# A change to a kernel

A Trainium2 kernel in Tile. Each change is traced through the code before it is run; then its result is given, and at the end why.

## The inputs

From the reference program:

~~~python
kernel_name = 'mk_adaln_d2_jaxref_r8_c3ef0d'
~~~

The reference program's inputs, by name, type and shape:

~~~text
L0_attn_x: float32 [8, 512, 128]
L0_attn_Wqkv: float32 [128, 384]
L0_attn_bqkv: float32 [384]
L0_attn_Wout: float32 [128, 128]
L0_attn_bout: float32 [128]
L0_ffn_w_gate: float32 [352, 128]
L0_ffn_w_up: float32 [352, 128]
L0_ffn_w_down: float32 [128, 352]
L0_c: float32 [8, 128]
L0_wmod: float32 [128, 768]
L1_attn_w_qkv: float32 [384, 128]
L1_attn_b_qkv: float32 [384]
L1_attn_w1_write: float32 [64, 128]
L1_attn_w2_write: float32 [64, 128]
L1_attn_w1_read: float32 [64, 128]
L1_attn_w2_read: float32 [64, 128]
L1_attn_w_out: float32 [128, 128]
L1_attn_b_out: float32 [128]
L1_attn_decay_logits: float32 [16]
L1_attn_bias_scale: float32 [16]
L1_ffn_w1_w: float32 [512, 128]
L1_ffn_w1_s: float32 [512]
L1_ffn_w2_w: float32 [512, 128]
L1_ffn_w2_s: float32 [512]
L1_ffn_h1_w: float32 [512, 512]
L1_ffn_h1_s: float32 [512]
L1_ffn_h2_w: float32 [512, 512]
L1_ffn_h2_s: float32 [512]
L1_ffn_w3_w: float32 [128, 512]
L1_ffn_w3_s: float32 [128]
L1_c: float32 [8, 128]
L1_wmod: float32 [128, 768]
~~~

## The kernel

This version passes the check below. Parts that the changes do not touch are left out, as marked.

~~~python
from contextlib import ExitStack
import numpy as np
import concourse.bass as bass
import concourse.tile as tile
from concourse import mybir
from concourse._compat import with_exitstack
from concourse.masks import make_identity
F32 = mybir.dt.float32
BF16 = mybir.dt.bfloat16
AF = mybir.ActivationFunctionType
ALU = mybir.AluOpType
AX = mybir.AxisListType
PSUM = bass.MemoryType.PSUM
P = 128
B, T, D = 8, 512, 128
NT = T // P
FF0, CH0 = 352, 88
NC0 = FF0 // CH0
FF1 = 512
NC1 = FF1 // P
H, DH, NL = 16, 8, 6
VW = DH + 1
NG = H // 4
KR = DH + NL
NEG = -1.0e30
@with_exitstack
def kernel_body(ctx: ExitStack, tc: tile.TileContext, a: dict, out: bass.AP):
# ... lines 28 to 43 stand in the diff
        return t
    def load_rows(name, n, pool=const):
        return load(name, [P, n], a[name].partition_broadcast(P), nc.scalar, pool)
    X = const.tile([P, B * NT, D], F32, name="X")
    def load_x(b):
        nc.sync.dma_start(
            out=X[:, b * NT : (b + 1) * NT, :],
# ... lines 51 to 57 stand in the diff
    setup = tc.tile_pool(name="setup", bufs=1)
    sp = setup.__enter__()
    cT0 = load("c0T", [P, B], eng=nc.scalar, pool=sp)
    cT1 = load("c1T", [P, B], eng=nc.scalar, pool=sp)
    wmod0 = load("wmod0", [P, 6 * D], eng=nc.scalar, pool=sp)
    wmod1 = load("wmod1", [P, 6 * D], eng=nc.scalar, pool=sp)
    wqkv0 = load("wqkv0", [P, 3 * D], eng=nc.scalar, pool=c0)
    for b in range(1, 4):
        load_x(b)
    bqk0 = load("bqk0", [P, 2], eng=nc.scalar, pool=c0)
    bv0 = load_rows("bv0", D, c0)
    wout0 = load("wout0", [P, D], eng=nc.scalar, pool=c0)
    bout0 = load_rows("bout0", D, c0)
    for b in range(4, B):
        load_x(b)
    wg_raw = load(
        "w_gate", [CH0, NC0, D], a["w_gate"].rearrange("(c p) k -> p c k", p=CH0), pool=c0
    )
    wu_raw = load("w_up", [CH0, NC0, D], a["w_up"].rearrange("(c p) k -> p c k", p=CH0), pool=c0)
    wd_raw = load("w_down", [D, FF0], pool=c0)
    wA = load("wA", [P, 3 * D])
    wB = load("wB", [P, 192])
    wC = load("wC", [P, 64])
    bA = load_rows("bA", 3 * D)
    wo1 = load("wo1", [P, D])
    bo1 = load_rows("bo1", D)
    dec = const.tile([P, H + NG], F32, name="dec")
    nc.scalar.dma_start(out=dec[:, 0:H], in_=a["decay"].partition_broadcast(P))
    nc.scalar.dma_start(out=dec[:, H : H + NG], in_=a["decay_cols"])
    bsc = load_rows("bias_scale", H)
    rowsgn = load("rowsgn", [P, 3])
    w1 = load("w1", [P, FF1])
    w2 = load("w2", [P, FF1])
    scl = load("scl", [P, 4, NC1])
    h1 = load("h1", [P, NC1, FF1], a["h1"].rearrange("(k p) o -> p k o", p=P))
    h2 = load("h2", [P, NC1, FF1], a["h2"].rearrange("(k p) o -> p k o", p=P))
    w3 = load("w3", [P, NC1, D], a["w3"].rearrange("(k p) o -> p k o", p=P))
    w3s = load_rows("w3s", D)
    ident = const.tile([P, P], F32, name="ident")
    make_identity(nc, ident)
    eps = const.tile([P, 1], F32, name="eps")
    nc.gpsimd.memset(eps, 1.0e-5)
    def ln_stats(tag, half):
        n = B * NT // 2
        st = stat.tile([P, n, 6], F32, tag="st", name=f"st_{tag}_{half}")
        mv = stat.tile([P, n, 2], F32, tag="mv", bufs=4, name=f"mv_{tag}_{half}")
        for i in range(n):
            nc.vector.bn_stats(st[:, i, :], X[:, half * n + i, :])
            nc.vector.bn_aggr(mv[:, i, :], st[:, i, :])
        sd = stat.tile([P, n], F32, tag="sd", name=f"sd_{tag}_{half}")
        nc.scalar.activation(sd, mv[:, :, 1], AF.Sqrt, bias=eps[:, 0:1])
        rstd = stat.tile([P, n], F32, tag="rstd", bufs=4, name=f"rstd_{tag}_{half}")
        nc.vector.reciprocal(rstd, sd)
        return mv, rstd
    def ln_norm(pool, tag, stats, b):
        mv, rstd = stats[b // (B // 2)]
# ... lines 114 to 121 stand in the diff
            )
        return n
    def transposed(src, name):
        pt = tp(name)
        for t in range(NT):
            nc.tensor.transpose(pt[:, t * P : (t + 1) * P], src[:, t, :], ident)
        return pt
    stats = [ln_stats("a0", 0), ln_stats("a0", 1)]
    modT = []
    modb = []
    for l, (cT, wmod, chunks) in enumerate(
        ((cT0, wmod0, (2, 3, 4, 5)), (cT1, wmod1, (2, 5)))
    ):
        sc = sp.tile([P, B], F32, name=f"sc{l}")
        nc.scalar.activation(sc, cT, AF.Silu)
        scb = sp.tile([P, B, P], F32, name=f"scb{l}")
        nc.vector.tensor_copy(scb, sc.unsqueeze(2).to_broadcast([P, B, P]))
        pm = mm(f"modT{l}")
        for j in range(6):
            nc.tensor.matmul(
                pm[:, j * B : (j + 1) * B], lhsT=wmod[:, j * D : (j + 1) * D], rhs=sc,
                start=True, stop=True,
            )
        mt = const.tile([P, 6, B], F32, name=f"mt{l}")
        nc.vector.tensor_copy(mt.rearrange("p j b -> p (j b)"), pm[:, : 6 * B])
        for j in (1, 4):
            nc.vector.tensor_scalar_add(mt[:, j, :], mt[:, j, :], 1.0)
        modT.append(mt)
        nch = len(chunks)
        mb = (const if l else c0).tile([P, B, nch, D], F32, name=f"mb{l}")
        for b in range(B):
            pb = mm(f"modb{l}_{b}")
            for i, j in enumerate(chunks):
                nc.tensor.matmul(
                    pb[:, i * D : (i + 1) * D], lhsT=scb[:, b, :],
                    rhs=wmod[:, j * D : (j + 1) * D], start=True, stop=True,
                )
            nc.scalar.copy(mb[:, b].rearrange("p j d -> p (j d)"), pb[:, : nch * D])
        for i in (0, nch - 1):
            g = mb[:, :, i, :]
            ga = sp.tile([P, B, D], F32, tag="ga", name=f"ga{l}_{i}")
            gs = sp.tile([P, B, D], F32, tag="gs", name=f"gs{l}_{i}")
            nc.vector.scalar_tensor_tensor(ga, g, -1.0, g, ALU.mult, ALU.max)
            nc.vector.tensor_scalar_max(ga, ga, 0.25)
            nc.vector.tensor_scalar(gs, g, 0.0, 2.0, ALU.is_ge, ALU.mult)
            nc.vector.scalar_tensor_tensor(g, gs, -1.0, ga, ALU.add, ALU.mult)
        if l == 0:
            nc.vector.tensor_scalar_add(mb[:, :, 2, :], mb[:, :, 2, :], 1.0)
        modb.append(mb)
    setup.__exit__(None, None, None)
    def rows(ap, n):
        return ap.unsqueeze(1).to_broadcast([ap.shape[0], n, D])
    def add_gated_bias(pool, b, gate, bias):
        gb = pool.tile([P, D], F32, tag="gbias", name=f"gbias_{b}")
        nc.gpsimd.tensor_mul(gb, gate, bias)
        xb = X[:, b * NT : (b + 1) * NT, :]
        nc.gpsimd.tensor_add(xb, xb, rows(gb, NT))
    def fp4(pool, src, np_, n, name):
        nb = n // 16
        def t(tag, shape):
            return pool.tile([P, *shape], F32, tag=f"q_{tag}_{n}", name=f"q_{tag}_{name}")[:np_]
        blocks = src.rearrange("p (g k) -> p g k", k=16)
        amax = t("amax", [nb])
        nc.vector.tensor_reduce(amax, blocks, AX.X, ALU.max, apply_absolute_value=True)
        scale = t("scale", [nb])
        nc.vector.tensor_scalar(scale, amax, 1.0 / 6.0, 1e-12, ALU.mult, ALU.max)
        rs = t("rs", [nb])
        nc.vector.reciprocal(rs, scale)
        nc.vector.tensor_scalar_mul(rs, rs, 1.0 - 2.0 ** -24)
        def over(v):
            return v.unsqueeze(2).to_broadcast([np_, nb, 16])
        xn = t("xn", [n])
        nc.gpsimd.tensor_mul(xn.rearrange("p (g k) -> p g k", k=16), blocks, over(rs))
        big = pool.tile([P, n], BF16, tag=f"q_big_{n}", name=f"q_big_{name}")[:np_]
        nc.scalar.activation(big, xn, AF.Abs, scale=2.0 ** 22)
# ... lines 197 to 200 left out
        nc.vector.tensor_mul(xn.rearrange("p (g k) -> p g k", k=16),
                             lv.rearrange("p (g k) -> p g k", k=16), over(scale))
        return xn
    def attention0(pool, b, stats):
        xb = X[:, b * NT : (b + 1) * NT, :]
        n = ln_norm(pool, "a0", stats, b)
        ga = modb[0][:, b, 0, :]
        add_gated_bias(pool, b, ga, bout0)
        wo = pool.tile([P, D], F32, tag="wo", name=f"wo0_{b}")
        nc.gpsimd.tensor_mul(wo, wout0, ga)
        pt = transposed(n, f"n0T_{b}")
        hT = pool.tile([P, T], F32, tag="hT", name=f"hT0_{b}")
        nc.scalar.activation(
            hT, pt, AF.Identity, bias=modT[0][:, 0, b : b + 1], scale=modT[0][:, 1, b : b + 1]
        )
        qT = pool.tile([P, T], F32, tag="qT", name=f"qT_{b}")
        kT = pool.tile([P, T], F32, tag="kT", name=f"kT_{b}")
        pq = mm(f"pq_{b}")
        nc.tensor.matmul(pq, lhsT=wqkv0[:, 0:D], rhs=hT, start=True, stop=True)
        nc.vector.tensor_scalar(qT, pq, bqk0[:, 0:1], D ** -0.5, ALU.add, ALU.mult)
        pk = mm(f"pk_{b}")
        nc.tensor.matmul(pk, lhsT=wqkv0[:, D : 2 * D], rhs=hT, start=True, stop=True)
        nc.scalar.activation(kT, pk, AF.Identity, bias=bqk0[:, 1:2])
        v = pool.tile([P, NT, D], F32, tag="v", name=f"v_{b}")
        pv = mm(f"pv_{b}")
        for t in range(NT):
            nc.tensor.matmul(
                pv[:, t * P : (t + 1) * P], lhsT=hT[:, t * P : (t + 1) * P],
# ... lines 229 to 231 left out
        pT = pool.tile([P, NT, T], F32, tag="pT", name=f"pT_{b}")
        nm = pool.tile([P, NT], F32, tag="nm", name=f"nm_{b}")
        sums = pool.tile([P, NT], F32, tag="sums", name=f"sums_{b}")
        for t in range(NT):
            s = mm(f"s_{b}_{t}")
            nc.tensor.matmul(s, lhsT=qT[:, t * P : (t + 1) * P], rhs=kT, start=True, stop=True)
            nc.vector.tensor_reduce(nm[:, t : t + 1], s, AX.X, ALU.max, negate=True)
            pr = pool.tile([P, T], F32, tag="pr", bufs=3, name=f"pr_{b}_{t}")
            nc.scalar.activation(
                pr, s, AF.Exp, bias=nm[:, t : t + 1], accum_out=sums[:, t : t + 1]
            )
            pt = tp(f"prT_{b}_{t}")
            for k in range(NT):
                nc.tensor.transpose(pt[:, k * P : (k + 1) * P], pr[:, k * P : (k + 1) * P], ident)
            nc.vector.tensor_copy(
                pT[:, :, t * P : (t + 1) * P], pt.rearrange("p (k q) -> p k q", q=P)
# ... lines 248 to 250 left out
        po = acc(f"po_{b}")
        for k in range(NT):
            nc.tensor.matmul(po, lhsT=v[:, k, :], rhs=pT[:, k, :], start=(k == 0), stop=(k == NT - 1))
        oT = pool.tile([P, T], F32, tag="oT", name=f"oT_{b}")
        nc.scalar.copy(oT, po)
        py = acc(f"py_{b}")
        for t in range(NT):
            nc.tensor.matmul(
                py[:, t * P : (t + 1) * P], lhsT=oT[:, t * P : (t + 1) * P], rhs=wo,
                start=True, stop=True,
            )
        for t in range(NT):
            nc.vector.scalar_tensor_tensor(
                xb[:, t, :], py[:, t * P : (t + 1) * P], rs[:, t : t + 1], xb[:, t, :],
                ALU.mult, ALU.add,
            )
    nstats = []
    with tc.tile_pool(name="p_a0", bufs=2) as pool:
        for b in range(B):
            attention0(pool, b, stats)
            if b % (B // 2) == B // 2 - 1:
                nstats.append(ln_stats("f0", b // (B // 2)))
    stats = nstats
    def ffn0(pool, b, stats, wgT, wuT, wdT):
        xb = X[:, b * NT : (b + 1) * NT, :]
        n = ln_norm(pool, "f0", stats, b)
# ... lines 277 to 281 left out
        pt = transposed(q.rearrange("p (t d) -> p t d", d=D), f"q0T_{b}")
        hT = pool.tile([P, T], F32, tag="hT", name=f"hqT_{b}")
        nc.scalar.copy(hT, pt)
        y = pool.tile([P, NT, FF0], F32, tag="y", name=f"y_{b}")
        for t in range(NT):
            pg, pu = mm(f"pg_{b}_{t}"), mm(f"pu_{b}_{t}")
            x_t = hT[:, t * P : (t + 1) * P]
# ... lines 289 to 295 left out
        yT = pool.tile([CH0, NC0, T], F32, tag="yT", name=f"yT_{b}")
        po = acc(f"pd_{b}")
        for t in range(NT):
            pt = tp(f"yTp_{b}_{t}")
            for c in range(NC0):
                nc.tensor.transpose(pt[:CH0, c * P : (c + 1) * P], q[:, t, c, :], ident)
            nc.scalar.copy(
                yT[:, :, t * P : (t + 1) * P], pt[:CH0].rearrange("p (c q) -> p c q", q=P)
            )
            for c in range(NC0):
                nc.tensor.matmul(
                    po[:, t * P : (t + 1) * P], lhsT=yT[:, c, t * P : (t + 1) * P],
                    rhs=wd[:, c, :], start=(c == 0), stop=(c == NC0 - 1),
                )
        nc.vector.tensor_add(xb, xb, po.rearrange("p (t d) -> p t d", d=D))
    nstats = []
    with tc.tile_pool(name="p_f0", bufs=2) as pool:
# ... lines 313 to 315 left out
        for raw, dst, name in ((wg_raw, wgT, "wg"), (wu_raw, wuT, "wu")):
            q = fp4(pool, raw.rearrange("p c k -> p (c k)"), CH0, NC0 * D, name)
            pt = tp(f"{name}T")
            for c in range(NC0):
                nc.tensor.transpose(
                    pt[:, c * CH0 : (c + 1) * CH0], q[:, c * D : (c + 1) * D], ident[:CH0, :CH0]
                )
            nc.scalar.copy(dst, pt[:, :FF0])
        q = fp4(pool, wd_raw, D, FF0, "wd")
        pt = tp("wdT")
        for c in range(NC0):
            nc.tensor.transpose(pt[:CH0, c * D : (c + 1) * D], q[:, c * CH0 : (c + 1) * CH0], ident)
        nc.scalar.copy(wdT.rearrange("p c d -> p (c d)"), pt[:CH0])
        for b in range(B):
            ffn0(pool, b, stats, wgT, wuT, wdT)
            if b % (B // 2) == B // 2 - 1:
                nstats.append(ln_stats("a1", b // (B // 2)))
    stats = nstats
    layer0.__exit__(None, None, None)
    banks.__exit__(None, None, None)
    def lines_setup(pool):
        e = pool.tile([P, H + NG], F32, tag="dec_e", bufs=1, name="dec_e")
        nc.scalar.activation(e, dec, AF.Exp, scale=-1.0)
        nc.vector.tensor_scalar_add(e, e, 1.0)
        nc.vector.reciprocal(e, e)
        nc.vector.tensor_scalar_max(e, e, 2.0 ** -63)
        lnd = pool.tile([P, H + NG], F32, tag="lnd", bufs=1, name="lnd")
# ... lines 343 to 359 stand in the diff
        )
        nc.vector.tensor_scalar_max(df, df, 0.0)
        dk = pool.tile([P, NG, T], F32, tag="dk", bufs=1, name="dk")
        dq = pool.tile([P, NG, P], F32, tag="dq", bufs=1, name="dq")
        for g in range(NG):
            nc.scalar.activation(dk[:, g, :384], io, AF.Exp, scale=lnd[:, H + g : H + g + 1])
            nc.scalar.activation(dq[:, g, :], iq, AF.Exp, scale=lnd[:, H + g : H + g + 1])
        nc.vector.tensor_copy(dk[:, :, 384:], rowsgn[:, 2:3].unsqueeze(1).to_broadcast([P, NG, P]))
        wdiag = pool.tile([P, H, P], F32, tag="wdiag", bufs=1, name="wdiag")
        for h in range(H):
            nc.scalar.activation(wdiag[:, h, :], df, AF.Exp, scale=lnd[:, h : h + 1])
        nc.gpsimd.affine_select(
            out=wdiag, in_=wdiag, compare_op=ALU.is_gt, fill=0.0, base=0,
            pattern=[[0, H], [-1, P]], channel_multiplier=1,
        )
        bqs = pool.tile([P, D], F32, tag="bqs", bufs=1, name="bqs")
        nc.vector.tensor_scalar_mul(bqs, bA[:, 0:D], DH ** -0.5)
        packs = {}
        for i in range(2):
            for name in ("q", "k"):
                pk = pool.tile(
# ... lines 381 to 399 stand in the diff
        hT = pool.tile([P, T + 1], F32, tag="hT", bufs=1, name=f"hT1_{b}")
        nc.vector.memset(hT[:, 0:1], 0.0)
        nc.scalar.activation(
            hT[:, 1:], pt, AF.Identity,
            bias=modT[1][:, 0, b : b + 1], scale=modT[1][:, 1, b : b + 1],
        )
# ... lines 406 to 421 stand in the diff
        ln = pool.tile([P, nln, NL], F32, tag="ln", bufs=1, name=f"ln_{b}")
        m2 = pool.tile([P, nln, NL], F32, tag="m2", bufs=1, name=f"m2_{b}")
        for dst, u, w in ((ln, p1, p2), (m2, p2, p1)):
            for i, at, num in ((0, 0, 3), (1, 3, 2), (2, 5, 1)):
                nc.gpsimd.tensor_mul(
                    dst[:, :, at : at + num],
                    u[:, :, i : i + 1].to_broadcast([P, nln, num]),
                    w[:, :, i + 1 : 4],
# ... lines 430 to 438 stand in the diff
            )
            nc.vector.tensor_add(
                kp[:, t, :, NL:KR], heads(pa[:, D : 2 * D]), heads(bA[:, D : 2 * D])
            )
            nc.vector.tensor_add(
                vp[:, t, : H * VW].rearrange("p (h e) -> p h e", e=VW)[:, :, 0:DH],
# ... lines 445 to 569 stand in the diff
                for j in range(4):
                    h = 4 * g + j
# ... lines 572 to 578 stand in the diff
        if g == 0:
            st["o", b] = pool.tile([P, NT, D], F32, tag="o", bufs=2, name=f"o1_{b}")
        o, po = st["o", b], st["po", b, g]
        og = pool.tile([P, NT, P], F32, tag="og", bufs=1, name=f"og_{b}_{g}")
        nc.scalar.copy(og.rearrange("p t q -> p (t q)"), po)
        yield
        pt = transposed(og, f"ogT_{b}_{g}").rearrange("p (r e) -> p r e", e=32)
        rs = pool.tile([P, NT * 4], F32, tag="rs", name=f"rs1_{b}_{g}")
        nc.vector.reciprocal(rs, pt[:, :, DH])
        nc.vector.tensor_mul(
            o[:, :, g * 32 : (g + 1) * 32].rearrange("p t (j e) -> p t j e", e=DH),
            pt[:, :, 0:DH].rearrange("p (t j) e -> p t j e", t=NT),
            rs.rearrange("p (t j) -> p t j", t=NT).unsqueeze(3).to_broadcast([P, NT, 4, DH]),
        )
        yield
        if g == NG - 1:
            xb = X[:, b * NT : (b + 1) * NT, :]
            pt = transposed(o, f"o1T_{b}")
# ... lines 597 to 679 stand in the diff
            g1 = pool.tile([P, HB, NC1, T], F32, tag="g1", bufs=1, name=f"g1_{half}")
            for i in range(HB):
                b = half * HB + i
                n = ln_norm(pool, "f1", stats, b)
                pt = transposed(n, f"n3T_{b}")
                hT = pool.tile([P, T], F32, tag="hT", name=f"hT3_{b}")
                nc.scalar.activation(
                    hT, pt, AF.Identity,
                    bias=modT[1][:, 3, b : b + 1], scale=modT[1][:, 4, b : b + 1],
                )
                for c in range(NC1):
                    pg, pu = mm(f"pg1_{b}_{c}"), mm(f"pu1_{b}_{c}")
                    cols = slice(c * P, (c + 1) * P)
                    nc.tensor.matmul(pg, lhsT=w1[:, cols], rhs=hT, start=True, stop=True)
                    nc.tensor.matmul(pu, lhsT=w2[:, cols], rhs=hT, start=True, stop=True)
                    sg = pool.tile([P, T], F32, tag="silu", name=f"silu1_{b}_{c}")
                    nc.scalar.activation(sg, pg, AF.Silu, scale=scl[:, 0, c : c + 1])
                    nc.vector.scalar_tensor_tensor(
                        g1[:, i, c, :], pu, scl[:, 1, c : c + 1], sg, ALU.mult, ALU.mult
                    )
            for i in range(HB):
                b = half * HB + i
                xb = X[:, b * NT : (b + 1) * NT, :]
                gs = pool.tile([P, D], F32, tag="gs", name=f"gs3_{b}")
                nc.gpsimd.tensor_mul(gs, w3s, modb[1][:, b, 1, :])
                wb = pool.tile([P, NC1, D], F32, tag="wb", name=f"w3b_{b}")
                nc.gpsimd.tensor_mul(wb, w3, rows(gs, NC1))
                src = g1[:, i]
                for l, w in enumerate((h1, h2)):
                    g = pool.tile([P, NC1, T], F32, tag=f"g{l + 2}", name=f"g{l + 2}_{b}")
                    for c in range(NC1):
                        ph = mm(f"ph{l}_{b}_{c}")
                        for k in range(NC1):
                            nc.tensor.matmul(
                                ph, lhsT=w[:, k, c * P : (c + 1) * P], rhs=src[:, k, :],
                                start=(k == 0), stop=(k == NC1 - 1),
                            )
                        nc.scalar.activation(
                            g[:, c, :], ph, AF.Gelu, scale=scl[:, 2 + l, c : c + 1]
                        )
                    src = g
                py = acc(f"py3_{b}")
                for t in range(NT):
                    for k in range(NC1):
                        nc.tensor.matmul(
                            py[:, t * P : (t + 1) * P], lhsT=src[:, k, t * P : (t + 1) * P],
                            rhs=wb[:, k, :], start=(k == 0), stop=(k == NC1 - 1),
                        )
                nc.vector.tensor_add(xb, xb, py.rearrange("p (t d) -> p t d", d=D))
                nc.sync.dma_start(out=out[b].rearrange("(t p) d -> p t d", p=P), in_=xb)
# ... lines 730 to 737 stand in the diff
    return {
        "x": f["L0_attn_x"],
        "wqkv0": f["L0_attn_Wqkv"],
        "bqk0": f["L0_attn_bqkv"][: 2 * D].reshape(2, D).T,
        "bv0": f["L0_attn_bqkv"][2 * D :],
        "wout0": f["L0_attn_Wout"],
        "bout0": f["L0_attn_bout"],
        "w_gate": f["L0_ffn_w_gate"],
        "w_up": f["L0_ffn_w_up"],
        "w_down": f["L0_ffn_w_down"],
        "c0T": f["L0_c"].T,
        "wmod0": f["L0_wmod"],
        "c1T": f["L1_c"].T,
        "wmod1": f["L1_wmod"],
        "wA": f["L1_attn_w_qkv"].T,
        "bA": f["L1_attn_b_qkv"],
        "wC": f["L1_attn_w1_write"].T,
        "wB": np.concatenate(
            [f["L1_attn_w1_read"].T, f["L1_attn_w2_write"].T, f["L1_attn_w2_read"].T], axis=1
        ),
        "wo1": f["L1_attn_w_out"].T,
        "bo1": f["L1_attn_b_out"],
        "decay": f["L1_attn_decay_logits"],
        "decay_cols": np.repeat(f["L1_attn_decay_logits"].reshape(NG, 4), 32, axis=1).T,
        "bias_scale": f["L1_attn_bias_scale"],
        "rowsgn": np.stack(
            [v.ravel() for v in (sign, line, head)], axis=1
        ),
        "w1": f["L1_ffn_w1_w"].T,
        "w2": f["L1_ffn_w2_w"].T,
        "h1": f["L1_ffn_h1_w"].T,
        "h2": f["L1_ffn_h2_w"].T,
        "w3": f["L1_ffn_w3_w"].T,
# ... lines 771 to 775 left out
def kernel(**inputs):
# ... lines 777 to 786 left out
    out = nc.dram_tensor("out_x", (B, T, D), F32, kind="ExternalOutput").ap()
# ... lines 788 to 791 left out
~~~

## The check

Each version is built for the chip and then run in the instruction-level simulator with its race detector on. The run must end, and the outputs must be finite and agree with the reference within bounds. A version can fail by a data race, a semaphore race, a deadlock, NaN or inf, wrong values, a read of memory that it has not written, or a refusal by the build. The simulator fills memory that was never written with NaN and refuses most reads of bytes that still belong to an earlier tile. Tile gives a tile its slot at its first write; tiles of one tag take their slots in the order in which the code first writes them, while other ready work may be reordered; a deadlock over slots is found when the kernel is built.

## Change 1, to the kernel above

~~~diff
--- before.py
+++ after.py
@@ -28,16 +28,15 @@
     nc = tc.nc
     const = ctx.enter_context(tc.tile_pool(name="const", bufs=1))
     stat = ctx.enter_context(tc.tile_pool(name="stat", bufs=2))
-    ps = ctx.enter_context(tc.tile_pool(name="ps", bufs=2, space=PSUM))
-    four = None
+    four, tps = None, 2
     def mm(name):
         return four.tile([P, 512], F32, tag="mm", bufs=4, name=name)
-    def quad(name):
-        return four.tile([P, 4, 512], F32, tag="quad", bufs=1, name=name)
+    def pair(tag, bufs, name):
+        return four.tile([P, 2, 512], F32, tag=tag, bufs=bufs, name=name)
     def tp(name):
-        return ps.tile([P, 512], F32, tag="tp", bufs=2, name=name)
+        return four.tile([P, 512], F32, tag="tp", bufs=tps, name=name)
     def acc(name):
-        return ps.tile([P, 512], F32, tag="acc", bufs=2, name=name)
+        return four.tile([P, 512], F32, tag="acc", bufs=2, name=name)
     def load(name, shape, src=None, eng=None, pool=const):
         t = pool.tile(shape, F32, name=f"c_{name}")
         (eng or nc.sync).dma_start(out=t, in_=a[name] if src is None else src)
@@ -51,7 +50,7 @@
             in_=a["x"][b].rearrange("(t p) d -> p t d", p=P),
         )
     load_x(0)
-    banks = tc.tile_pool(name="ps_l0", bufs=4, space=PSUM)
+    banks = tc.tile_pool(name="ps_l0", bufs=2, space=PSUM)
     four = banks.__enter__()
     layer0 = tc.tile_pool(name="layer0", bufs=1)
     c0 = layer0.__enter__()
@@ -114,8 +113,20 @@
         n = pool.tile(
             [P, NT, D], F32, tag="n", bufs=1 if tag == "a1" else 2, name=f"n_{tag}_{b}"
         )
+        if tag == "a1":
+            i = (b % (B // 2)) * NT
+            nb = stat.tile([P, NT], F32, tag="nb", name=f"nb_{b}")
+            nc.vector.scalar_tensor_tensor(
+                nb, mv[:, i : i + NT, 0], -1.0, rstd[:, i : i + NT], ALU.mult, ALU.mult
+            )
         for t in range(NT):
             i = (b % (B // 2)) * NT + t
+            if tag == "a1":
+                nc.scalar.activation(
+                    n[:, t, :], X[:, b * NT + t, :], AF.Identity, bias=nb[:, t : t + 1],
+                    scale=rstd[:, i : i + 1],
+                )
+                continue
             nc.vector.tensor_scalar(
                 n[:, t, :], X[:, b * NT + t, :], mv[:, i, 0:1], rstd[:, i : i + 1],
                 ALU.subtract, ALU.mult,
@@ -343,17 +354,17 @@
         nc.scalar.activation(lnd, e, AF.Ln)
         nc.vector.tensor_tensor(lnd, lnd, dec, ALU.min)
         nc.vector.tensor_scalar_mul(lnd[:, H:], lnd[:, H:], rowsgn[:, 1:2])
-        io = pool.tile([P, 384], F32, tag="pT", bufs=8, name="io")
+        io = pool.tile([P, 2, T], F32, tag="pr", bufs=4, name="io")[:, 0, :384]
         nc.gpsimd.iota(
             io, pattern=[[-1, 384]], base=384, channel_multiplier=0,
             allow_small_or_imprecise_dtypes=True,
         )
-        iq = pool.tile([P, P], F32, tag="pT", bufs=8, name="iq")
+        iq = pool.tile([P, 2, T], F32, tag="pr", bufs=4, name="iq")[:, 0, :P]
         nc.gpsimd.iota(
             iq, pattern=[[1, P]], base=0, channel_multiplier=0,
             allow_small_or_imprecise_dtypes=True,
         )
-        df = pool.tile([P, P], F32, tag="pT", bufs=8, name="df")
+        df = pool.tile([P, 2, T], F32, tag="pr", bufs=4, name="df")[:, 0, :P]
         nc.gpsimd.iota(
             df, pattern=[[-1, P]], base=0, channel_multiplier=1,
             allow_small_or_imprecise_dtypes=True,
@@ -381,19 +392,28 @@
                     [P, NT, H, 32], F32, tag=f"pack_{name}{i}", bufs=1, name=f"pack_{name}{i}"
                 )
                 nc.gpsimd.memset(pk, 0.0)
+                if name == "k":
+                    nc.gpsimd.memset(pk[:, :, :, KR : KR + 1], 1.0)
                 packs[name, i] = pk
             pk = pool.tile([P, NT, H * VW + 32 - VW], F32, tag=f"pack_v{i}", bufs=1, name=f"pack_v{i}")
             nc.gpsimd.memset(pk, 1.0)
             packs["v", i] = pk
         return dk, dq, wdiag, bqs, packs
-    UNITS = (((0, 0), (1, P)), ((2, 0),), ((3, 0),))
+    UNITS = (((3, 0),), ((2, 0), (0, 3 * P)), ((1, 0),))
+    def rsqrt(out, tmp, v):
+        nc.scalar.activation(tmp, v, AF.Ln)
+        nc.scalar.activation(out, tmp, AF.Exp, scale=-0.5)
+        nc.gpsimd.tensor_mul(tmp, out, out)
+        nc.gpsimd.tensor_mul(tmp, tmp, v)
+        nc.gpsimd.tensor_scalar(tmp, tmp, -0.5, 1.5, ALU.mult, ALU.add)
+        nc.gpsimd.tensor_mul(out, out, tmp)
     def front1(pool, st, b, stats, bqs, packs):
         xb = X[:, b * NT : (b + 1) * NT, :]
         qp, kp, vp = (packs[name, b % 2] for name in "qkv")
         n = ln_norm(pool, "a1", stats, b)
         ga = modb[1][:, b, 0, :]
         add_gated_bias(pool, b, ga, bo1)
-        st["wo", b] = wo = pool.tile([P, D], F32, tag="wo", name=f"wo1_{b}")
+        st["wo", b] = wo = pool.tile([P, D], F32, tag="wo", bufs=3, name=f"wo1_{b}")
         nc.gpsimd.tensor_mul(wo, wo1, ga)
         yield
         pt = transposed(n, f"n1T_{b}")
@@ -406,16 +426,23 @@
         yield
         pw = pool.tile([P, 2, NT, 2 * H * 4], F32, tag="pw", bufs=1, name=f"pw_{b}")
         heads = lambda ap: ap.rearrange("p (h e) -> p h e", e=DH)
-        for t in range(NT):
-            cur = hT[:, 1 + t * P : 1 + (t + 1) * P]
-            pb = acc(f"pb_{b}_{t}")
-            nc.tensor.matmul(
-                pb[:, 0:64], lhsT=hT[:, t * P : (t + 1) * P], rhs=wC, start=True, stop=True
-            )
-            nc.tensor.matmul(pb[:, 64:256], lhsT=cur, rhs=wB, start=True, stop=True)
-            nc.scalar.copy(pw[:, :, t, :], pb[:, 0:256].rearrange("p (i r) -> p i r", i=2))
-            if t % 2:
-                yield
+        for half in range(2):
+            pb = tp(f"pb_{b}_{half}")
+            for i in range(2):
+                t, at = 2 * half + i, 256 * i
+                nc.tensor.matmul(
+                    pb[:, at : at + 64], lhsT=hT[:, t * P : (t + 1) * P], rhs=wC,
+                    start=True, stop=True,
+                )
+                nc.tensor.matmul(
+                    pb[:, at + 64 : at + 256], lhsT=hT[:, 1 + t * P : 1 + (t + 1) * P], rhs=wB,
+                    start=True, stop=True,
+                )
+            nc.scalar.copy(
+                pw[:, :, 2 * half : 2 * half + 2, :],
+                pb.rearrange("p (t i r) -> p i t r", t=2, i=2),
+            )
+            yield
         nln = NT * 2 * H
         p1 = pw[:, 0].rearrange("p t (r e) -> p (t r) e", e=4)
         p2 = pw[:, 1].rearrange("p t (r e) -> p (t r) e", e=4)
@@ -430,9 +457,24 @@
                 )
             yield
         nc.gpsimd.tensor_sub(ln, ln, m2)
+        nc.scalar.activation(m2, ln, AF.Square)
+        ss = pool.tile([P, nln], F32, tag="ss", bufs=1, name=f"ss_{b}")
+        nc.vector.tensor_reduce(ss, m2, AX.X, ALU.add)
+        nc.vector.tensor_scalar_max(ss, ss, 1e-24)
+        lg = pool.tile([P, nln], F32, tag="lg", bufs=1, name=f"lg_{b}")
+        rn = pool.tile([P, NT, 2, H], F32, tag="rn", bufs=1, name=f"rn_{b}")
+        rv = rn.rearrange("p t w h -> p (t w h)")
+        rsqrt(rv, lg, ss)
+        yield
+        nc.gpsimd.tensor_mul(
+            rn[:, :, 1, :], rn[:, :, 1, :], bsc.unsqueeze(1).to_broadcast([P, NT, H])
+        )
+        yield
+        lnv = ln.rearrange("p (t w h) e -> p t w h e", t=NT, w=2)
+        over = lambda w: rn[:, :, w, :].unsqueeze(3).to_broadcast([P, NT, H, NL])
         for t in range(NT):
             cur = hT[:, 1 + t * P : 1 + (t + 1) * P]
-            pa = acc(f"pa_{b}_{t}")
+            pa = tp(f"pa_{b}_{t}")
             nc.tensor.matmul(pa[:, : 3 * D], lhsT=cur, rhs=wA, start=True, stop=True)
             nc.vector.scalar_tensor_tensor(
                 qp[:, t, :, NL:KR], heads(pa[:, 0:D]), DH ** -0.5, heads(bqs), ALU.mult, ALU.add
@@ -445,125 +487,126 @@
                 heads(pa[:, 2 * D : 3 * D]), heads(bA[:, 2 * D : 3 * D]),
             )
             if t == 1:
-                nc.scalar.activation(m2, ln, AF.Square)
-                ss = pool.tile([P, nln], F32, tag="ss", bufs=1, name=f"ss_{b}")
-                nc.vector.tensor_reduce(ss, m2, AX.X, ALU.add)
-                nc.vector.tensor_scalar_max(ss, ss, 1e-24)
+                nc.gpsimd.tensor_mul(kp[:, :, :, 0:NL], lnv[:, :, 0], over(0))
+                nc.gpsimd.tensor_mul(qp[:, :, :, 0:NL], lnv[:, :, 1, :, ::-1], over(1))
             yield
-        lg = pool.tile([P, nln], F32, tag="lg", bufs=1, name=f"lg_{b}")
-        nc.scalar.activation(lg, ss, AF.Ln)
-        rn = pool.tile([P, NT, 2, H], F32, tag="rn", bufs=1, name=f"rn_{b}")
-        rv = rn.rearrange("p t w h -> p (t w h)")
-        nc.scalar.activation(rv, lg, AF.Exp, scale=-0.5)
-        nc.gpsimd.tensor_mul(lg, rv, rv)
-        nc.gpsimd.tensor_mul(lg, lg, ss)
-        nc.gpsimd.tensor_scalar(lg, lg, -0.5, 1.5, ALU.mult, ALU.add)
-        nc.gpsimd.tensor_mul(rv, rv, lg)
-        nc.gpsimd.tensor_mul(
-            rn[:, :, 1, :], rn[:, :, 1, :], bsc.unsqueeze(1).to_broadcast([P, NT, H])
-        )
-        yield
-        lnv = ln.rearrange("p (t w h) e -> p t w h e", t=NT, w=2)
-        over = lambda w: rn[:, :, w, :].unsqueeze(3).to_broadcast([P, NT, H, NL])
-        nc.gpsimd.tensor_mul(kp[:, :, :, 0:NL], lnv[:, :, 0], over(0))
-        nc.gpsimd.tensor_mul(qp[:, :, :, 0:NL], lnv[:, :, 1, :, ::-1], over(1))
-        yield
-    def prep1(pool, st, b, g, packs, dk, dq):
-        qp, kp = packs["q", b % 2], packs["k", b % 2]
-        pq, pk = tp(f"pqT_{b}_{g}"), tp(f"pkT_{b}_{g}")
-        for src, dst in ((qp, pq), (kp, pk)):
-            for t in range(NT):
-                nc.tensor.transpose(
-                    dst[:, t * P : (t + 1) * P],
-                    src[:, t, 4 * g : 4 * g + 4, :].rearrange("p h e -> p (h e)"), ident,
-                )
-        qT = pool.tile([P, T], F32, tag="qT", name=f"q1T_{b}_{g}")
-        nc.scalar.copy(qT, pq)
-        kT = pool.tile([P, T], F32, tag="kT", name=f"k1T_{b}_{g}")
-        nc.scalar.activation(kT, pk, AF.Copy, scale=rowsgn[:, 0:1])
-        qd = pool.tile([P, NT, P], F32, tag="qd", name=f"qd_{b}_{g}")
+    def prep_q(pool, st, b, g, packs, dq):
+        pt = tp(f"pqT_{b}_{g}")
+        turned(pt, packs["q", b % 2], g)
+        qT = pool.tile([P, T], F32, tag="qT", bufs=1, name=f"q1T_{b}_{g}")
+        nc.scalar.copy(qT, pt)
+        st["qT", b, g], st["qd", b, g] = qT, decayed(pool, "qd", qT, dq, b, g)
+    def turned(pt, src, g):
+        for t in range(NT):
+            nc.tensor.transpose(
+                pt[:, t * P : (t + 1) * P],
+                src[:, t, 4 * g : 4 * g + 4, :].rearrange("p h e -> p (h e)"), ident,
+            )
+    def decayed(pool, tag, qT, dq, b, g):
+        qd = pool.tile([P, NT, P], F32, tag=tag, name=f"{tag}_{b}_{g}")
         nc.gpsimd.tensor_mul(
             qd, qT.rearrange("p (t q) -> p t q", q=P),
             dq[:, g, :].unsqueeze(1).to_broadcast([P, NT, P]),
         )
-        kd = []
-        for t in range(NT):
-            kd.append(
-                pool.tile([P, (t + 1) * P], F32, tag=f"kd{t}", name=f"kd{t}_{b}_{g}")
+        return qd
+    def prep_k(pool, st, b, g, packs, dk):
+        pt = tp(f"pkT_{b}_{g}")
+        turned(pt, packs["k", b % 2], g)
+        kT = pool.tile([P, T], F32, tag="kT", bufs=1, name=f"k1T_{b}_{g}")
+        nc.scalar.activation(kT, pt, AF.Copy, scale=rowsgn[:, 0:1])
+        kd = [None] * NT
+        for t in (3, 2, 0, 1):
+            kd[t] = pool.tile(
+                [P, (t + 1) * P], F32, tag=f"kd{t}", bufs=3, name=f"kd{t}_{b}_{g}"
             )
             nc.gpsimd.tensor_mul(kd[t], kT[:, : (t + 1) * P], dk[:, g, 384 - t * P :])
-        st["prep", b, g] = qT, kT, qd, kd
-    def lines1(pool, st, b, g, wdiag):
-        qT, kT = st["prep", b, g][:2]
-        pi = quad(f"pi_{b}_{g}")
+        st["kT", b, g], st["kd", b, g] = kT, kd
+    def prep_m(pool, st, b, g, packs, dq):
+        pt = tp(f"pmT_{b}_{g}")
+        turned(pt, packs["q", b % 2], g)
+        mT = pool.tile([P, T], F32, tag="mT", bufs=1, name=f"m1T_{b}_{g}")
+        nc.scalar.copy(mT, pt)
+        st["qm", b, g] = decayed(pool, "qm", mT, dq, b, g)
+    def lines1(st, b, g, i):
+        qT, kT = st["qT", b, g], st["kT", b, g]
+        st["pi", b, g, i] = pi = pair("px", 2, f"pi_{b}_{g}_{i}")
         for t in range(NT):
             tile_t = slice(t * P, (t + 1) * P)
-            for j in range(4):
-                rl = slice(32 * j, 32 * j + NL)
+            for j in range(2):
+                rl = slice(32 * (2 * i + j), 32 * (2 * i + j) + NL)
                 nc.tensor.matmul(
                     pi[:, j, tile_t], lhsT=qT[rl, tile_t], rhs=kT[rl, tile_t],
                     start=True, stop=True,
                 )
-        st["bias", b, g] = bias = pool.tile([P, 4, NT, P], F32, tag="bias", name=f"bias_{b}_{g}")
-        for j in range(4):
+    def bias1(pool, st, b, g, i, wdiag):
+        pi = st["pi", b, g, i]
+        st["bias", b, g, i] = bias = pool.tile(
+            [P, 2, NT, P], F32, tag="bias", bufs=5, name=f"bias_{b}_{g}_{i}"
+        )
+        for j in range(2):
             nc.vector.tensor_mul(
                 bias[:, j], pi[:, j].rearrange("p (t k) -> p t k", k=P),
-                wdiag[:, 4 * g + j, :].unsqueeze(1).to_broadcast([P, NT, P]),
+                wdiag[:, 4 * g + 2 * i + j, :].unsqueeze(1).to_broadcast([P, NT, P]),
             )
             nc.gpsimd.affine_select(
                 out=bias[:, j], in_=bias[:, j], compare_op=ALU.is_ge, fill=NEG, base=0,
                 pattern=[[0, NT], [-1, P]], channel_multiplier=1,
             )
-    def scores1(st, b, g, u):
-        qT, kT, qd, kd = st["prep", b, g]
-        st["s", b, g, u] = s = quad(f"s1_{b}_{g}_{u}")
+    def scores1(st, b, g, u, i):
+        st["s", b, g, u, i] = s = pair("px", 2, f"s1_{b}_{g}_{u}_{i}")
         for t, at in UNITS[u]:
-            for j in range(4):
-                rk = slice(32 * j, 32 * j + KR)
+            for j in range(2):
+                rk = slice(32 * (2 * i + j), 32 * (2 * i + j) + KR)
                 nc.tensor.matmul(
-                    s[:, j, at : at + (t + 1) * P], lhsT=qd[rk, t, :], rhs=kd[t][rk, :],
-                    start=True, stop=True,
-                )
-    def softmax1(pool, st, b, g, u, i):
-        s, bias, unit, two = st["s", b, g, u], st["bias", b, g], UNITS[u], slice(2 * i, 2 * i + 2)
-        if i == 0:
-            st["pr", b, g, u] = (
-                pool.tile([P, 4, T], F32, tag="pr", name=f"pr1_{b}_{g}_{u}"),
-                pool.tile([P, 2, 4], F32, tag="nm", bufs=4, name=f"nm1_{b}_{g}_{u}"),
-            )
-        pr, nm = st["pr", b, g, u]
+                    s[:, j, at : at + (t + 1) * P], lhsT=st["qd", b, g][rk, t, :],
+                    rhs=st["kd", b, g][t][rk, :], start=True, stop=True,
+                )
+    def maxima1(st, b, g, u, i, packs):
+        s, bias, unit = st["s", b, g, u, i], st["bias", b, g, i], UNITS[u]
+        t = unit[0][0]
         if len(unit) == 2:
-            diag = s[:, two].rearrange("p j (n c) -> p j n c", c=2 * P)[:, :, :, 0:P]
-            nc.vector.tensor_add(diag, diag, bias[:, two, 0:2, :])
+            diag, tiles = s[:, :, t * P :], bias[:, :, t::-t, :]
+            diag = diag.rearrange("p j (n c) -> p j n c", c=P)
         else:
-            t = unit[0][0]
-            diag = s[:, two, t * P : (t + 1) * P]
-            nc.vector.tensor_add(diag, diag, bias[:, two, t, :])
-        for n, (t, at) in enumerate(unit):
-            end = at + (t + 1) * P
-            nc.vector.tensor_reduce(nm[:, n, two], s[:, two, at:end], AX.X, ALU.max, negate=True)
-        for j in (2 * i, 2 * i + 1):
-            for n, (t, at) in enumerate(unit):
-                end = at + (t + 1) * P
-                nc.scalar.activation(
-                    pr[:, j, at:end], s[:, j, at:end], AF.Exp, bias=nm[:, n, j : j + 1]
-                )
-    def width1(u):
+            diag, tiles = s[:, :, t * P : (t + 1) * P], bias[:, :, t, :]
+        nc.vector.tensor_add(diag, diag, tiles)
+        h = 4 * g + 2 * i
+        for t, at in unit:
+            nc.vector.tensor_reduce(
+                packs["q", b % 2][:, t, h : h + 2, KR], s[:, :, at : at + (t + 1) * P], AX.X,
+                ALU.max, negate=True,
+            )
+    def bank2(st, b, g, u, i):
+        st["p", b, g, u, i] = p = pair("py", 1, f"s2_{b}_{g}_{u}_{i}")
+        bias = st["bias", b, g, i]
+        for j in range(2):
+            for n, (t, at) in enumerate(UNITS[u]):
+                nc.tensor.matmul(
+                    p[:, j, at + t * P : at + (t + 1) * P], lhsT=bias[:, j, t, :], rhs=ident,
+                    is_transpose=True, start=(n == 0), stop=False, skip_group_check=True,
+                )
+    def scores2(st, b, g, u, i):
+        p = st["p", b, g, u, i]
+        for t, at in UNITS[u]:
+            for k in range(t + 1):
+                for j in range(2):
+                    rk = slice(32 * (2 * i + j), 32 * (2 * i + j) + KR + 1)
+                    nc.tensor.matmul(
+                        p[:, j, at + k * P : at + (k + 1) * P],
+                        lhsT=st["kd", b, g][t][rk, k * P : (k + 1) * P],
+                        rhs=st["qm", b, g][rk, t, :], start=False, stop=True,
+                        skip_group_check=True,
+                    )
+    def exp1(pool, st, b, g, u, i):
         t, at = UNITS[u][-1]
-        return at + (t + 1) * P
-    def turn1(pool, st, b, g, u, j):
-        pr, width = st["pr", b, g, u][0], width1(u)
-        pt = tp(f"pr1T_{b}_{g}_{u}_{j}")
-        for c in range(0, width, P):
-            nc.tensor.transpose(pt[:, c : c + P], pr[:, j, c : c + P], ident)
-        pT = pool.tile([P, T], F32, tag="pT", bufs=8, name=f"p1T_{b}_{g}_{u}_{j}")
-        st["pT", b, g, u, j] = pT, pt
-    def turned1(st, b, g, u, j):
-        pT, pt = st["pT", b, g, u, j]
-        nc.scalar.copy(pT[:, : width1(u)], pt[:, : width1(u)])
+        end = at + (t + 1) * P
+        st["pr", b, g, u, i] = pr = pool.tile(
+            [P, 2, T], F32, tag="pr", bufs=4, name=f"pr1_{b}_{g}_{u}_{i}"
+        )
+        nc.scalar.activation(pr[:, :, :end], st["p", b, g, u, i][:, :, :end], AF.Exp)
     def values1(st, b, g, u, packs):
         if u == 0:
-            st["po", b, g] = acc(f"po1_{b}_{g}")
+            st["po", b, g] = four.tile([P, 512], F32, tag="po", bufs=1, name=f"po1_{b}_{g}")
         po, vp = st["po", b, g], packs["v", b % 2]
         for t, at in UNITS[u]:
             for k in range(t + 1):
@@ -572,7 +615,7 @@
                     nc.tensor.matmul(
                         po[32 * j : 32 * j + 32, t * P : (t + 1) * P],
                         lhsT=vp[:, k, h * VW : h * VW + 32],
-                        rhs=st["pT", b, g, u, j][0][:, at + k * P : at + (k + 1) * P],
+                        rhs=st["pr", b, g, u, j // 2][:, j % 2, at + k * P : at + (k + 1) * P],
                         start=(k == 0), stop=(k == t),
                     )
     def outcome1(pool, st, b, g):
@@ -597,83 +640,76 @@
             oT = pool.tile([P, T], F32, tag="oT", bufs=1, name=f"o1Ts_{b}")
             nc.scalar.copy(oT, pt)
             yield
-            py = acc(f"py1_{b}")
+            py = tp(f"py1_{b}")
             for t in range(NT):
                 nc.tensor.matmul(
                     py[:, t * P : (t + 1) * P], lhsT=oT[:, t * P : (t + 1) * P], rhs=st["wo", b],
                     start=True, stop=True,
                 )
             nc.vector.tensor_add(xb, xb, py.rearrange("p (t d) -> p t d", d=D))
-            yield
+            yield "done"
+    def tables():
+        return nc.scalar.preload_act_table_set("natural_log_exp_and_others")
     def attention1(pool, stats, dk, dq, wdiag, bqs, packs):
         st = {}
         groups = [(b, g) for b in range(B) for g in range(NG)]
-        go = lambda gen: next(gen, None)
-        first = front1(pool, st, 0, stats, bqs, packs)
-        for _ in first:
+        front = ended = iter(())
+        def at(n):
+            return groups[n] if 0 <= n < len(groups) else None
+        for _ in front1(pool, st, 0, stats, bqs, packs):
             pass
-        prep1(pool, st, 0, 0, packs, dk, dq)
-        lines1(pool, st, 0, 0, wdiag)
-        front = ended = iter(())
-        for at, (b, g) in enumerate(groups):
-            before = groups[at - 1] if at else None
-            after = groups[at + 1] if at + 1 < len(groups) else None
-            if g == 0:
-                for _ in front:
-                    pass
-                front = front1(pool, st, b + 1, stats, bqs, packs) if b + 1 < B else iter(())
-            scores1(st, b, g, 0)
-            if before:
-                values1(st, *before, 2, packs)
-                ended = outcome1(pool, st, *before)
-                go(ended)
-            if after and after[0] == b:
-                prep1(pool, st, *after, packs, dk, dq)
-            softmax1(pool, st, b, g, 0, 0)
-            softmax1(pool, st, b, g, 0, 1)
-            go(front)
-            for u in (1, 2, 3):
-                now = (b, g, u)
-                if u < 3:
-                    scores1(st, *now)
-                elif after:
-                    if after[0] != b:
-                        for _ in front:
-                            pass
-                        prep1(pool, st, *after, packs, dk, dq)
-                    lines1(pool, st, *after, wdiag)
-                go(ended)
-                past = (b, g, u - 1)
-                turn1(pool, st, *past, 0)
-                turned1(st, *past, 0)
-                turn1(pool, st, *past, 1)
-                turned1(st, *past, 1)
-                if u < 3:
-                    softmax1(pool, st, *now, 0)
-                turn1(pool, st, *past, 2)
-                turned1(st, *past, 2)
-                turn1(pool, st, *past, 3)
-                if u < 3:
-                    softmax1(pool, st, *now, 1)
-                turned1(st, *past, 3)
-                if u > 1:
-                    values1(st, b, g, u - 2, packs)
-                go(front)
-        values1(st, *groups[-1], 2, packs)
-        for _ in outcome1(pool, st, *groups[-1]):
+        for n in range(-2, len(groups) + 1):
+            past, second, first, new = (at(n + i) for i in range(-1, 3))
+            if n % NG == NG - 1 and n // NG + 2 < B:
+                front = front1(pool, st, n // NG + 2, stats, bqs, packs)
+            for s in range(8):
+                if s == 0 and second:
+                    prep_m(pool, st, *second, packs, dq)
+                elif s in (1, 5, 6, 7):
+                    next(front, None)
+                elif s == 3 and new:
+                    prep_q(pool, st, *new, packs, dq)
+                elif s == 4 and new:
+                    prep_k(pool, st, *new, packs, dk)
+                if s in (2, 5, 6, 7):
+                    next(ended, None)
+                i = s % 2
+                two = (*second, s // 2 - 1, 1 - i) if second and s > 1 else None
+                if two:
+                    bank2(st, *two)
+                if s < 6 and first:
+                    scores1(st, *first, s // 2, i)
+                elif s > 5 and new:
+                    lines1(st, *new, i)
+                if two:
+                    scores2(st, *two)
+                    exp1(pool, st, *two)
+                if s < 6 and first:
+                    maxima1(st, *first, s // 2, i, packs)
+                elif s > 5 and new:
+                    bias1(pool, st, *new, i, wdiag)
+                if s == 0 and past:
+                    values1(st, *past, 2, packs)
+                    ended = outcome1(pool, st, *past)
+                    next(ended)
+                elif s in (4, 6) and second:
+                    values1(st, *second, s // 2 - 2, packs)
+        for _ in ended:
             pass
+    tps = 1
     with (
         tc.tile_pool(name="ps_a1", bufs=1, space=PSUM) as four,
         tc.tile_pool(name="p_a1", bufs=2) as pool,
     ):
-        tables = lines_setup(pool)
-        nc.scalar.preload_act_table_set("natural_log_exp_and_others")
+        ready = lines_setup(pool)
+        tc.keep_in_program_order(tables())
         with tc.manual_schedule():
-            attention1(pool, stats, *tables)
+            attention1(pool, stats, *ready)
+    tps = 2
     stats = [ln_stats("f1", 0), ln_stats("f1", 1)]
     HB = B // 2
     with (
-        tc.tile_pool(name="ps_f1", bufs=4, space=PSUM) as four,
+        tc.tile_pool(name="ps_f1", bufs=2, space=PSUM) as four,
         tc.tile_pool(name="p_f1", bufs=2) as pool,
     ):
         for half in range(2):
@@ -730,8 +766,8 @@
 def _layout(i):
     f = {k: np.asarray(v) for k, v in i.items()}
     sign, line, head = (np.zeros((4, 32), np.float32) for _ in range(3))
-    head[:, NL:KR] = 1.0
-    sign[:, NL:KR] = 1.0
+    head[:, NL : KR + 1] = 1.0
+    sign[:, NL : KR + 1] = 1.0
     sign[:, :NL] = np.array([1, -1, 1, 1, -1, 1], np.float32)
     line[:, :NL] = 1.0
     cols = lambda v: v.reshape(NC1, P).T
~~~

### Trace

1. Hunks in order.
- Pools: `ps` goes; `tp`, `acc`, `mm` and the new `pair` come from `four`, and `tps` sets the bufs of `tp`.
- `ps_l0` bufs 4 to 2.
- `ln_norm` for "a1" moves to ScalarE with a new `nb`.
- `lines_setup`: `io`, `iq`, `df` use tag `pr`.
- The k packs get a 1.0 column at KR; `UNITS` is reordered; `rsqrt` is added; `wo` has bufs 3.
- `front1`: `pb` holds two tiles, and the normalisation moves earlier.
- `prep_q/k/m`, `lines1`, `bias1`, `scores1`, `maxima1`, `bank2`, `scores2`, `exp1` replace the softmax with its turned copies.
- `values1` reads `pr`; `py1` uses `tp`; there is a new pipeline in `attention1`; `ps_f1` bufs 2; `_layout` extends `head` and `sign` to KR+1.

2. PSUM banks. Layer 0: mm 4 + tp 2 + acc 2 = 8. a1: px 2×2, py 1×2, po 1, tp 1 = 8. f1: 4 + 2 + 2 = 8. Eight banks exist, so all three fit. `acc` is no longer called in a1: `pb`, `pa`, `py1` use `tp`, and `po` has its own tag.

3. SBUF in `p_a1`, per partition. kd grows by 5 KiB, bias by 4, qm by 4, mT by 2, wo by 0.5. The `pT` tag frees 16, and qT and kT free 2 each. `pr` stays 16 KiB. The net is a decrease.

4. `ln_norm`: `nb = mv * -1.0 * rstd` over [P,4], then Identity with scale rstd and bias nb gives (x − mean)·rstd. For b=5, i is 4, matching the half's index. `nb` is written before its readers.

5. `front1`: `pb` has columns 0:64, 64:256, 256:320, 320:512. Each matmul is complete in itself, and a later `start=True` clears only bits, not data. The copy maps (t i r) with r=128 into `pw[:, :, 2*half:2*half+2, :]`, shape [P,2,2,128] on both sides. `rsqrt(rv, lg, ss)` is the former sequence, and the GpSimd operands are all in SBUF. `rn[:, :, 1]` is scaled before `over(1)` is used at t == 1.

6. When does a front overwrite packs still in use? At n=3, front is b=2, writing packs of parity 0, while second=(0,3). Four `next` calls fall in each n (s=1,5,6,7). The yields are norm, hT, two pw halves (n=3); ln, m2, rsqrt, bsc (n=4); four pa tiles (n=5). The q pack's last reader for b=0 is `prep_m` at n=3 s=0, and the v pack's is `values1(past, 2)` at n=4 s=0. The first pack write is at n=5 s=1, later. All twelve steps end at n=5 s=7, and `prep_q` for (2,0) is at n=6 s=3. Batch 1 starts at n=-1, ends at n=1, and is needed at n=2. The order closes.

7. Could slots deadlock in manual order? Every `tp` tile is written and drained before the next yield or return. `px`: `scores1`/`maxima1`, or `lines1`/`bias1`, finish within one s. `py`: `bank2`, `scores2`, `exp1` likewise. `po`: made at s=4 of n, filled at s=6, finished at s=0 of n+1, copied to `og` by `next(ended)`, and the next one is made at s=4.
`bias`, bufs 5: at s=6, second and first hold four, so the new i=0 takes the fifth. At s=7, second's i=1 is already finished, and `bank2` for its i=0 precedes `bias1`.
kd, bufs 3: groups n, n+1, n+2 are live, and n−1 ended at the previous s=7. `pr`, bufs 4: at s=4, u0's two and u1's first make three, then `values1` frees two. `wo`, bufs 3: at n=3 batches 0, 1, 2 are live. `qT` and `kT` (bufs 1) end in `lines1` at s=7 and are remade at s=3 and 4. No cycle appears.

8. First trips: n=-2 has only new=(0,0): `prep_q`, `prep_k`, `lines1`, `bias1`. n=-1: first=(0,0) gets scores and maxima. n=0: second=(0,0) gets `prep_m`, then `two` at s=2..7 = (0,1),(0,0),(1,1),(1,0),(2,1),(2,0). `values1` at s=4 takes u=0 after both its exps (s=2,3); s=6 takes u=1 after s=4,5; u=2 waits for the next s=0. The last trip, n=32, has only past. `outcome1` is advanced at s=0,2,5,6,7, enough for its four yields.

9. `maxima1`: u=1 is t=2 at 0 and t=0 at 384. `s[:, :, 256:]` splits into 256:384 (t=2 diagonal) and 384:512 (t=0 diagonal); `bias[:, :, 2::-2, :]` gives t=2, 0. They match. Only one PSUM input is used. The reduce writes −max into column KR=14 for two heads; u=0,1,2 cover t=3,2,0,1, all before `prep_m`. Column KR in an earlier `prep_q` holds zero or an old maximum, but `scores1` uses rows up to KR only.

10. Does row KR reach `scores2` intact? The k column is memset to 1.0 and `sign` is 1 there. `line` is 0, so `lnd` is 0 and dq, dk are exp(0); `head` is 1, so `dk[..., 384:]` is 1. The added product is −max. On diagonal blocks the line rows of dk are 0, and the bias tile supplies that term. Closed.

11. Accumulation in `py`: each j is one 2 KiB bank. u=1: the transpose for t=2 has `start=True`, clearing the bank and writing 256:384; t=0 has start False, bits clear, so it overwrites 384:512. `scores2` columns 0:256 are clear and overwritten, and 256:512 carry bits, so it adds. The Trainium skill's PSUM page says an fp32 transpose did set its bits, the exception being bf16 and fp8 outputs; the operands here are F32. u=0 and u=2 go alike. `exp1` reads 512, 512, 256 columns, all written. −1e30 stays finite and its exp is 0.

12. Two TensorE writers of one bank: `bank2` uses all 128 rows, `scores2` a 32-row strip at 32·(2i+j). Can they collide? The PSUM page's measured error is for different row tiles of one tiling mode; here the strip lies inside the full array. The TensorE page says LDWEIGHTS overlaps only when row groups differ and that matmuls start and complete in order. The strips of j=0 and j=1 write different banks. This looks ordered, with some residue.

13. `values1`: `pr` is [key, j, query]; the rhs for t=0 is columns 384:512 of u=1, as `exp1` wrote. The k loop is outermost within t, and j lies in separate quadrants, so the `start` at k=0 clears only its own quadrant. Correct.

14. `tc.keep_in_program_order`, `is_transpose` and `skip_group_check` depend on builder code not printed. Nothing printed contradicts them.

15. Weighing: no printed line fails. The riskiest new access is `scores2` adding onto the transposed bias with `start=False`; it is closed by `start=(n == 0)` in `bank2` together with fp32 bits being set. The forecast is a pass, with small doubt over mixed row tiles in one bank.

Verdict before the run: it passes the check (chance of passing: 79 in 100).

### Result

The version passed the check. It also gave the right result on a Trainium2 chip.

## Why change 1 passed

A near version deadlocked:

~~~text
DeadlockException: Deadlock detected!
Tile wo1_2_3411 (needed by I-3412, InstTensorTensor from kernel.py::417) is waiting for a slot of tag 'wo' of pool 'p_a1' (bufs=2); all of that tag's slots are held by wo1_0_2404, wo1_1_2546.
If the tiles on a line above must be live at the same time, raise bufs= for their tag or give some of them another tag.
  line 824, in kernel: with tile.TileContext(nc) as tc:
~~~

From that version to this one:

~~~diff
--- before.py
+++ after.py
@@ -414,5 +414,5 @@
         ga = modb[1][:, b, 0, :]
         add_gated_bias(pool, b, ga, bo1)
-        st["wo", b] = wo = pool.tile([P, D], F32, tag="wo", name=f"wo1_{b}")
+        st["wo", b] = wo = pool.tile([P, D], F32, tag="wo", bufs=3, name=f"wo1_{b}")
         nc.gpsimd.tensor_mul(wo, wo1, ga)
         yield
~~~

The pass depends on `wo` slots. `front1` writes `st["wo", b]` in its first stretch, and `outcome1` reads it in the `py1` matmuls after that batch's last group.

The guard `n % NG == NG - 1` starts batch 2's front at n = 3, and its first `next(front, None)` is at s = 1. Batch 0's last group is then `second`. It becomes `past` at n = 4, where `py1` reads `wo1_0`. `wo1_1` was written at n = -1 and is needed until n = 8. Three tiles are therefore live, which `bufs=3` on that line covers.

The near version differs only there: its tag inherits `bufs=2` from `p_a1`. The message names `wo1_2` waiting while `wo1_0` and `wo1_1` hold all slots. Under `tc.manual_schedule()` the waiting `wo1_2` write holds up the GpSimd work written after it, such as the `qd` multiply of group (1, 1), and the releasing `py1` read stands on TensorE behind `scores1` of that group, which needs `qd`, so the slot never frees. The build stops, and no program reaches a chip.

The deciding rule, a slot held until its tile's last reader, comes from the message and the code. The other main risk, `scores2` adding onto transposed bias, rests on `start=(n == 0)` and on the PSUM page, where an fp32 transpose sets its bits.

The trace in hindsight. The deciding step for the near fault is 7: "`wo`, bufs 3: at n=3 batches 0, 1, 2 are live" recounts correctly, though step 15 ranks `scores2` as riskiest. Bank sums in step 2 (4+2+1+1 in a1), the twelve yields in step 6 and the order in step 8 also recount. Step 14 rested on unseen builder behaviour; the pass shows those arguments are accepted. Step 12's doubt about a full-array and a strip write in one bank is settled for this program by the right result on the chip, which the simulator pass alone would not do.

To carry over. When a manually ordered pipeline starts a later batch's front before an earlier batch's last reader, count the live tiles of each tag written in that front and compare with its `bufs`, including tags that inherit the pool's default.
